# A change to a kernel

A Trainium2 kernel in raw Bass for eight cores. Each change is traced through the code before it is run; then its result is given, and at the end why.

## The inputs

From the reference program:

~~~python
kernel_name = 'mk_recurrent_d1_jaxref_2048_cb9241'
def setup_inputs(seed: int = 0):
    np.random.seed(seed)
    _w = jnp.asarray
    def _L0_attn_setup():
        import jax, jax.numpy as jnp
        import numpy as np
        B, L, DM, H, N = (4, 4096, 2048, 32, 128)
        HD = DM // H
        key = jax.random.key(seed)
        ks = jax.random.split(key, 6)
        x = jax.random.normal(ks[0], (B, L, DM), dtype=jnp.float32)
        Wx = jax.random.normal(ks[1], (DM, 2 * N + H), dtype=jnp.float32) * 0.02
        Wg = jax.random.normal(ks[2], (DM, DM), dtype=jnp.float32) * 0.02
        bg = jnp.zeros((DM,), dtype=jnp.float32)
        Wo = jax.random.normal(ks[3], (DM, DM), dtype=jnp.float32) * 0.02
        A = -1.0 + 0.1 * jax.random.normal(ks[4], (H, N), dtype=jnp.float32)
        Dp = jnp.ones((H,), dtype=jnp.float32)
        return {'x': x, 'Wx': Wx, 'Wg': Wg, 'bg': bg, 'Wo': Wo, 'A': A, 'Dp': Dp}
    _L0_attn_in = _L0_attn_setup()
    def _L0_ffn_setup():
        import jax, jax.numpy as jnp
        import numpy as np
        DIM = 2048
        INNER = 8192
        EPS_RMS = 1e-06
        EPS_Q = 1e-05
        def simple_rms_norm(x, dim):
            rms = jnp.sqrt(jnp.mean(x * x, axis=-1, keepdims=True) + EPS_RMS)
            return x / rms * dim ** (-0.5)
        def activation_quant(x):
            scale = 127.0 / jnp.clip(jnp.max(jnp.abs(x), axis=-1, keepdims=True), EPS_Q)
            return jnp.clip(jnp.round(x * scale), -128, 127) / scale
        def weight_quant(w):
            return jnp.sign(w) * jnp.mean(jnp.abs(w))
        def bit_linear(x, w, b, dim_in):
            x_norm = simple_rms_norm(x, dim_in)
            x_q = activation_quant(x_norm)
            w_q = weight_quant(w)
            return jnp.einsum('bsd,od->bso', x_q, w_q) + b
        key = jax.random.key(seed)
        k1, k2, k3, k4, k5 = jax.random.split(key, 5)
        bound1 = 1.0 / np.sqrt(DIM)
        bound2 = 1.0 / np.sqrt(INNER)
        return {'x': jax.random.normal(k1, (4, 2048, DIM), dtype=jnp.float32), 'w1': jax.random.uniform(k2, (INNER, DIM), jnp.float32, -bound1, bound1), 'b1': jax.random.uniform(k3, (INNER,), jnp.float32, -bound1, bound1), 'w2': jax.random.uniform(k4, (DIM, INNER), jnp.float32, -bound2, bound2), 'b2': jax.random.uniform(k5, (DIM,), jnp.float32, -bound2, bound2)}
    _L0_ffn_in = _L0_ffn_setup()
    _d = {
        "L0_attn_x": _L0_attn_in["x"],
        "L0_attn_Wx": _L0_attn_in["Wx"],
        "L0_attn_Wg": _L0_attn_in["Wg"],
        "L0_attn_bg": _L0_attn_in["bg"],
        "L0_attn_Wo": _L0_attn_in["Wo"],
        "L0_attn_A": _L0_attn_in["A"],
        "L0_attn_Dp": _L0_attn_in["Dp"],
        "L0_ffn_w1": _L0_ffn_in["w1"],
        "L0_ffn_b1": _L0_ffn_in["b1"],
        "L0_ffn_w2": _L0_ffn_in["w2"],
        "L0_ffn_b2": _L0_ffn_in["b2"],
    }
    _x0 = _d["L0_attn_x"]
    _d["L0_attn_x"] = jax.random.normal(jax.random.fold_in(jax.random.key(seed), 1), (4, 2048, 2048), dtype=_x0.dtype)
    del _x0
    return _d
~~~

## The kernel

This version passes the check below. Parts that the changes do not touch are left out, as marked.

~~~python
import numpy as np
import ml_dtypes
from contextlib import ExitStack
import concourse.bass as bass
import concourse.mybir as mybir
from concourse.bass_utils import run_bass_kernel_spmd
F32 = mybir.dt.float32
BF16 = mybir.dt.bfloat16
I32 = mybir.dt.int32
AF = mybir.ActivationFunctionType
ALU = mybir.AluOpType
AX = mybir.AxisListType
B_, T, D = 4, 2048, 2048
H, N, HD = 32, 128, 64
INNER = 8192
TOWN = 1024
NCORES = 8
SQD = float(np.sqrt(D))
MAGIC = 12582912.0
def build_program():
# ... lines 21 to 28 left out
    Wo_hbm = dram("Wo", [D, D], F32)
# ... lines 30 to 32 left out
    b1B_hbm = dram("b1B", [128, INNER], F32)
# ... lines 34 to 42 left out
    s_hbm = dram("ssc", [32, 128, 512], F32, "Internal")
    al2_hbm = dram("al2sc", [1, 128], F32, "Internal")
# ... lines 45 to 68 left out
    def turn_of(n):
        return own_turn(n) if own_turn(n) is not None else other_turn(n)
# ... lines 71 to 74 left out
        return n - U0 if U0 <= n < U0 + 64 else None
    def weigh_of(n):
# ... lines 77 to 82 stand in the diff
            ORDER1.append((sign_of(n), True, True))
        if resum_of(n) is not None:
# ... lines 85 to 88 left out
    PLACE1 = {q: i for i, (q, sg, _) in enumerate(ORDER1) if sg}
    REPLACE1 = {q: i for i, (q, sg, _) in enumerate(ORDER1) if not sg}
# ... lines 91 to 103 left out
    with ExitStack() as ctx:
        base = nc.sbuf_base
        base = (base + 31) // 32 * 32
        def sb(name, at, cols, dt):
            return nc.alloc_sbuf_tensor_at(name, [128, cols], dt, offset=base + at)
        KB = 1024
        ls = sb("ls", 0, 48, F32)
        magic = sb("magic", 192, 1, F32)
        qsm = sb("qsm", 256, 128, F32)
        eyeb = sb("eyeb_t", 768, 128, BF16)
        At = sb("At_t", 1024, 32, F32)
        Dpc = sb("Dpc_t", 1152, 16, F32)
# ... lines 116 to 128 stand in the diff
        w1f = [sb("w1f0", 102 * KB, 2048, F32), sb("w1f1", 110 * KB, 2048, F32), sb("w1f2", 62 * KB, 2048, F32)]
        ev1 = [sb(f"ev1_{i}", (22 + 2 * i) * KB, 512, F32) for i in range(4)]
        k1T = sb("k1T", 30 * KB, 16 * TOWN, BF16)
        xnT_ow = sb("xnT_ow", 70 * KB, 16 * TOWN, BF16)
        xo = [sb(f"xo{i}", (166 + 8 * i) * KB, D, F32) for i in range(3)]
        xno = [sb(f"xno{L}", (134 + 4 * L) * KB, D, BF16) for L in range(8)]
        xnT_ot = sb("xnT_ot", 134 * KB, 16 * TOWN, BF16)
        xt = [sb(f"xt{i}", (166 + 8 * i) * KB, D, F32) for i in range(2)]
        xnb = [sb(f"xnb{i}", (182 + 4 * i) * KB, D, BF16) for i in range(2)]
        vq = sb("vq", 190 * KB, D, F32)
        k1b = [sb(f"k1b{i}", (198 + 4 * i) * KB, D, BF16) for i in range(2)]
        WxB = sb("WxB", 190 * KB, 16 * 320, BF16)
        eB = sb("eB", 166 * KB, T, F32)
        Cfm = sb("Cfm", 174 * KB, TOWN, F32)
        bsel = sb("bsel_t", 178 * KB, H * 128, BF16)
        selst = sb("selst_t", 186 * KB, 16 * 128, BF16)
        ehl = sb("ehl", 201 * KB, T, BF16)
        d_t = [sb(f"d{i}", (134 + 4 * i) * KB, TOWN, F32) for i in range(6)]
        a_t = [sb("a0", 158 * KB, TOWN, F32), sb("a1", 162 * KB, TOWN, F32), sb("a2", 190 * KB, TOWN, F32)]
# ... lines 148 to 168 stand in the diff
        xin = [sb(f"xin{i}", (134 + 2 * i) * KB, 512, F32) for i in range(4)]
        sin8 = [sb(f"sin8_{i}", (6 + 2 * i) * KB, 512, F32) for i in range(8)]
        xin8 = [sb(f"xin8_{i}", (22 + 2 * i) * KB, 512, F32) for i in range(4)]
        pm = ctx.enter_context(nc.psum_tensor("pm", [128, 4096], F32))
        pmb = pm.bitcast(BF16)
        def S(name):
            return ctx.enter_context(nc.semaphore(name))
        const_in, eye_in, ones_set, exp_set = S("const_in"), S("eye_in"), S("ones_set"), S("exp_set")
# ... lines 177 to 180 left out
        magic_set, q1a_done = S("magic_set"), S("q1a_done")
# ... lines 182 to 187 left out
        ev1_dve, ev1_act = S("ev1_dve"), S("ev1_act")
        s1_out = [S(f"s1_out{i}") for i in range(4)]
        al_v, al_p = S("al_dve"), S("al_pe")
# ... lines 191 to 193 left out
        pu_done, dm_done, ln_done, ex_done, dd_done = S("pu_done"), S("dm_done"), S("ln_done"), S("ex_done"), S("dd_done")
        sc_done, yp_done, py_done = S("sc_done"), S("yp_done"), S("py_done")
# ... lines 196 to 202 stand in the diff
        q1_done, q2_done, tp_done, tev_done = S("q1_done"), S("q2_done"), S("tp_done"), S("tev_done")
        wo_in = [S(f"wo_in{i}") for i in range(2)]
        wo_done, sev_done = S("wo_done"), S("sev_done")
        s_out = [S(f"s_out{i}") for i in range(3)]
# ... lines 207 to 210 left out
        al2_v, al2_out, al2_in = S("al2_dve"), S("al2_out"), S("al2_in")
# ... lines 212 to 219 left out
        def bank(b):
            return pm[:, b * 512:(b + 1) * 512]
        def bank_bf(b):
            return pmb[:, b * 1024:(b + 1) * 1024]
# ... lines 224 to 237 left out
            return c if c < 3 else (3, 4, 0)[c % 3]
        def wg_ready(c):
# ... lines 240 to 247 stand in the diff
            if L < 3:
                return xh_in[L], 16
# ... lines 250 to 253 left out
            return xo[L % 3] if L < 8 else xt[L % 2]
        def normed_tile(L):
# ... lines 256 to 265 stand in the diff
            return bank_bf(b).rearrange("p (k t) -> p k t", k=8)
        @block.sync
        def _(e):
            def x_first(L):
                e.dma_start(out=xo[L][:], in_=x_hbm[TOWN + L * 128:TOWN + (L + 1) * 128, :]).then_inc(xh_in[L], 16)
            for i, (q, sign, summed) in enumerate(ORDER1):
# ... lines 272 to 278 left out
                        e.wait_ge(resum1, RESUMS1[i - 3])
                e.dma_start(out=w1f[i % 3][:], in_=w1_hbm[q]).then_inc(w1_in[i % 3], 16)
# ... lines 281 to 293 stand in the diff
            e.wait_ge(z_done, 32)
            def b2_load(db):
                e.dma_start(out=b2B[db % 2][:], in_=b2B_hbm[:, db * 512:(db + 1) * 512]).then_inc(b2_in[db % 2], 16)
            def final_loads(v):
                db, t = v // 8, v % 8
                if v in (8, 16):
                    e.wait_ge(fz_done, v)
                    b2_load(db + 1)
# ... lines 302 to 312 left out
                e.dma_start(out=s_place(v)[:], in_=s_hbm[v]).then_inc(s_ready(v)[0], 16)
# ... lines 314 to 324 left out
            for i in range(PLACE2[48]):
# ... lines 326 to 329 left out
                if i == 8:
                    e.wait_ge(q2_done, 64)
                    for j in range(3):
                        e.wait_ge(s_out[j], 16 * (11, 11, 10)[j])
# ... lines 334 to 344 left out
        def _(e):
            e.dma_start(out=eyeb[:], in_=eyeb_hbm).then_inc(eye_in, 16)
# ... lines 347 to 353 left out
            def resum(q):
                i = REPLACE1[q]
                e.wait_ge(*w1_ready(i))
                e.activation(out=w1f[i % 3][:], in_=w1f[i % 3][:], func=AF.Abs,
                             accum_out=aw1[:, q:q + 1]).then_inc(resum1, 1)
# ... lines 359 to 370 left out
            def normed(L):
# ... lines 372 to 378 left out
                e.activation(out=normed_tile(L)[:], in_=x_tile(L)[:], func=AF.Identity, scale=ls[:, o + 10:o + 11],
                             bias=ls[:, o + 12:o + 13]).then_inc(xn_done, 1)
# ... lines 381 to 421 left out
            def project(p):
# ... lines 423 to 427 left out
                e.activation(out=eB[:, c0:c0 + 512], in_=bank(6), func=AF.Exp).then_inc(eB_set, 1)
# ... lines 429 to 431 left out
                if idx < 2:
                    e.activation(out=etmp[:64], in_=bank(7)[:64], func=AF.Exp, bias=maskc[:64, 0:1]).then_inc(e_set, 1)
                else:
                    e.activation(out=etmp[:64], in_=bank(7)[:64], func=AF.Exp).then_inc(e_set, 1)
            def unit(r):
                h, d, a = r // 2, d_t[r % 6], a_t[r % 3]
                e.wait_ge(dm_done, r + 1)
                e.activation(out=d[:], in_=d[:], func=AF.Ln, bias=1.0).then_inc(ln_done, 1)
# ... lines 440 to 444 left out
                e.activation(out=d[:], in_=d[:], func=AF.Square).then_inc(dd_done, 1)
            for n in range(NE, 128):
# ... lines 447 to 451 left out
                if p is not None:
                    project(p)
                if r is not None:
                    unit(r)
                if sign_of(n) is not None:
                    sign1(sign_of(n))
                if resum_of(n) is not None:
                    resum(resum_of(n))
# ... lines 460 to 500 stand in the diff
                    e.wait_ge(mx_done, 4 * t + 4)
                    if t == 4:
                        e.wait_ge(magic_set, 1)
                    for c in (1, 3):
                        rc = row[:, c * 2048:(c + 1) * 2048]
                        e.wait_ge(sq2_done, 4 * t + 4)
# ... lines 507 to 515 stand in the diff
            for db in range(4):
                for q in range(16 * db + 3, min(64, 16 * db + 19)) if db else range(2, 19):
                    i = PLACE2[q]
                    e.wait_ge(*w2_ready(i))
                    if q < 4:
                        e.wait_ge(q2_done, 64)
# ... lines 522 to 527 left out
                if db < 3:
                    for t in range(1, 8, 2):
                        v = 8 * db + t
                        e.wait_ge(f2_done, f2_tile_end(db, t))
                        if v >= 8:
                            e.wait_ge(S2_out[v % 8], 16 * (v // 8))
                        else:
                            for i in range(2):
                                e.wait_ge(s_out[i], 16 * 11)
                        e.activation(out=zb8[v % 8][:], in_=bank(t), func=AF.Copy).then_inc(ev2_act, 1)
# ... lines 538 to 540 left out
        def _(e):
            ns = 0
            e.memset(onesf[:], 1.0).then_inc(ones_set, 1)
            def abs_sum1(q):
                i = PLACE1[q]
                e.wait_ge(*w1_ready(i))
                e.reduce_sum(out=aw1[:, q:q + 1], in_=w1f[i % 3][:], axis=AX.X, apply_absolute_value=True).then_inc(abs1, 1)
            def evict1(n):
                if n % 2 == 0:
# ... lines 550 to 552 left out
                    e.tensor_copy(ev1[n % 4][:], bank(n % 4)).then_inc(ev1_dve, 1)
            def evict_xn(L):
# ... lines 555 to 557 left out
                e.tensor_copy(by_chunks(xnT_ow if L < 8 else xnT_ot, L % 8, 1), src_bank(5)).then_inc(evx_d, 1)
            def moments(L):
                o = 24 * (L % 2)
                e.wait_ge(*xl_ready(L))
                for j in range(4):
                    e.bn_stats(out=bnb[:, 6 * j:6 * j + 6], in_=x_tile(L)[:, j * 512:(j + 1) * 512]).then_inc(bn_done, 1)
# ... lines 564 to 566 left out
                e.bn_aggr(out=ls[:, o + 4:o + 6], in_=bnb[:]).then_inc(bn_done, 1)
                e.wait_ge(bn_done, 5 * L + 5)
            for L in range(8):
# ... lines 570 to 573 left out
                e.tensor_scalar(out=c_(7), in0=c_(5), scalar1=1e-5, scalar2=None, op0=ALU.add).then_inc(pin_done, 1)
                e.tensor_scalar(out=c_(8), in0=c_(5), scalar1=1.0 + 1e-6, scalar2=1e-11, op0=ALU.mult,
                                op1=ALU.add).then_inc(pin_done, 1)
# ... lines 577 to 613 left out
            def other_bias(L):
                o = 24 * (L % 2)
                e.wait_ge(pw_done, L + 1)
                e.scalar_tensor_tensor(out=ls[:, o + 12:o + 13], in0=ls[:, o + 4:o + 5], scalar=-1.0,
                                       in1=ls[:, o + 10:o + 11], op0=ALU.mult, op1=ALU.mult).then_inc(nb_done, 1)
            def project(p):
# ... lines 620 to 625 left out
                if idx >= 2:
                    e.wait_ge(pC_done, p + 1)
                    e.tensor_copy(Cfm[:, p * 512:(p + 1) * 512], bank(6)).then_inc(C_set, 1)
            def product(r):
# ... lines 630 to 639 left out
                e.tensor_mul(d_t[r % 6][:], eB[:, half * TOWN:(half + 1) * TOWN], pm[:, 2048:3072]).then_inc(dm_done, 1)
            def scan(r):
# ... lines 642 to 646 left out
                e.tensor_tensor_scan(out=d[:], data0=a_t[r % 3][:], data1=d[:],
                                     initial=d_t[(r - 1) % 6][:, TOWN - 1:TOWN] if r % 2 else 0.0,
                                     op0=ALU.mult, op1=ALU.add).then_inc(sc_done, 1)
# ... lines 650 to 655 left out
            for n in range(NE, 128):
# ... lines 657 to 668 left out
                if weigh_of(n) is not None:
                    weigh(weigh_of(n))
                if turn_of(n) is not None:
                    evict_xn(turn_of(n))
                if sign_of(n) is not None:
                    abs_sum1(sign_of(n))
# ... lines 675 to 709 stand in the diff
                e.reduce_sum(out=hs[:, 9:10], in_=hs[:, 0:4], axis=AX.X).then_inc(hst, 1)
                e.wait_ge(hst, 6 * t + 2)
                e.tensor_scalar(out=hs[:, 11:12], in0=hs[:, 9:10], scalar1=1.0, scalar2=1e-6 * INNER,
                                op0=ALU.mult, op1=ALU.add).then_inc(hst, 1)
                e.wait_ge(pw2_done, t + 1)
                e.tensor_scalar(out=a1col[:, 8 + t:9 + t], in0=hs[:, 8:9], scalar1=hs[:, 10:11], scalar2=1e-5,
                                op0=ALU.mult, op1=ALU.max).then_inc(hst, 1)
                e.wait_ge(hst, 6 * t + 4)
                e.reciprocal(out=hs[:, 12:13], in_=a1col[:, 8 + t:9 + t]).then_inc(hst, 1)
                e.wait_ge(hst, 6 * t + 5)
# ... lines 720 to 739 stand in the diff
                    q = ORDER2[i][0]
                    e.wait_ge(*w2_ready(i))
                    e.reduce_sum(out=aw1[:, 64 + q:65 + q], in_=w2f[i % 3][:], axis=AX.X,
                                 apply_absolute_value=True).then_inc(abs2, 1)
# ... lines 744 to 750 stand in the diff
                    if v >= 8:
                        e.wait_ge(S2_out[v % 8], 16 * (v // 8))
                    else:
                        for i in range(2):
# ... lines 755 to 763 stand in the diff
                e.wait_ge(si_done, v + 1)
# ... lines 765 to 770 left out
            for v in range(32):
                db, t = v // 8, v % 8
                e.wait_ge(b2_in[db % 2], 16 * (db // 2 + 1))
# ... lines 774 to 780 left out
                e.scalar_tensor_tensor(out=zb[v % 6][:], in0=src, scalar=a1col[:, 16 + t:17 + t],
                                       in1=b2B[db % 2][:], op0=ALU.mult, op1=ALU.add).then_inc(fz_done, 1)
# ... lines 783 to 790 left out
        def _(e):
            def group1(n):
                ib, t = GROUPS[n]
                if n >= 4:
                    e.wait_ge((ev1_dve, ev1_act)[n % 2], n // 2 - 1)
# ... lines 796 to 847 left out
            def spread(r):
# ... lines 849 to 852 left out
                else:
                    e.wait_ge(dm_done, r)
# ... lines 855 to 858 left out
            def y_sum(h):
# ... lines 860 to 863 left out
                for tc in range(2):
                    m = e.matmul(bank(6 + tc)[:64], onehot[:, 31 - h:95 - h],
                                 d_t[(2 * h + 1) % 6][:, tc * 512:(tc + 1) * 512], start=(h == 0), stop=(h == H - 1))
                m.then_inc(py_done, 1)
            def gate(c):
                e.wait_ge(*wg_ready(c))
                if c == 0:
                    e.wait_ge(ev1_dve, 64)
                    e.wait_ge(ev1_act, 64)
# ... lines 873 to 895 stand in the diff
                    e.wait_ge(const_in, 16 * 5)
                if turn_of(n) is not None:
                    turn(turn_of(n))
                if p is not None:
                    project(p)
                if r is not None:
                    spread(r)
                if ysum_of(n) is not None:
                    y_sum(ysum_of(n))
                group1(n)
# ... lines 906 to 943 stand in the diff
                    e.wait_ge(tev_done, 64)
                    e.wait_ge(sev_done, 32)
                elif g == 0:
                    e.wait_ge((ev2_dve, ev2_act)[t % 2], 4 * (db - 1) + t // 2 + 1)
                for c in range(4):
                    ic = 4 * g + c
                    m = e.matmul(bank(t), k2T[t][:, ic * 128:(ic + 1) * 128], sg2[q % 4][:, c * 512:(c + 1) * 512],
# ... lines 951 to 961 left out
        def _(e):
# ... lines 963 to 965 left out
            e.memset(pexp[:], -0.5).then_inc(exp_set, 1)
            e.memset(magic[:], MAGIC).then_inc(magic_set, 1)
            for L in range(16):
# ... lines 969 to 975 left out
                e.tensor_tensor(out=ls[:, o + 10:o + 10 + w], in0=ls[:, o + 7:o + 7 + w], in1=pexp[:, 0:w],
                                op=ALU.pow).then_inc(pw_done, 1)
# ... lines 978 to 997 left out
            e.dma_start(out=selst[:64], in_=sel_hbm).then_inc(sel_in, 16)
# ... lines 999 to 1006 left out
            e.wait_ge(yp_done, 32)
# ... lines 1008 to 1019 stand in the diff
                wg_load(c)
# ... lines 1021 to 1037 stand in the diff
                    e.wait_ge((ev2_dve, ev2_act)[t % 2], 4 * db + t // 2 + 1)
                    e.dma_start(out=S2_hbm[v], in_=zb8[v % 8][:]).then_inc(S2_out[v % 8], 16)
# ... lines 1040 to 1043 left out
            spill(0)
            spill(1)
# ... lines 1046 to 1052 stand in the diff
            for q in range(51, 64):
                w2_load(PLACE2[q])
    return nc
def host_inputs(full):
    x = np.asarray(full["L0_attn_x"], np.float32)
    Wx = np.asarray(full["L0_attn_Wx"], np.float32)
    WxP = np.concatenate([Wx[:, :N], Wx[:, 2 * N:], Wx[:, 2 * N:], Wx[:, N:2 * N]], axis=1)
# ... lines 1060 to 1071 left out
    Dpc = np.ascontiguousarray(np.repeat(Dp, HD).reshape(16, 128).T)
    bgc = np.ascontiguousarray(bg.reshape(16, 128).T)
    w1blk = np.ascontiguousarray(w1.reshape(16, 512, 4, 4, 128).transpose(0, 2, 4, 3, 1)).reshape(64, 128, 2048)
    w2blk = np.ascontiguousarray(w2.reshape(4, 512, 16, 4, 128).transpose(0, 2, 4, 3, 1)).reshape(64, 128, 2048)
    b1B = np.ascontiguousarray(np.broadcast_to(b1, (128, INNER)))
# ... lines 1077 to 1080 left out
    selst = np.zeros((64, 16, 128), ml_dtypes.bfloat16)
# ... lines 1082 to 1090 left out
    eyeb = np.eye(128).astype(ml_dtypes.bfloat16)
# ... lines 1092 to 1117 left out
~~~

## The check

Each version is built for the chip and then run in the instruction-level simulator with its race detector on. The run must end, and the outputs must be finite and agree with the reference within bounds. A version can fail by a data race, a semaphore race, a deadlock, NaN or inf, wrong values, a read of memory that it has not written, or a refusal by the build. The simulator fills memory that was never written with NaN and refuses most reads of bytes that still belong to an earlier tile.

## Change 1, to the kernel above

~~~diff
--- before.py
+++ after.py
@@ -77,6 +77,18 @@
         return (n - U0 - 4) // 2 if n >= U0 + 4 and (n - U0) % 2 == 0 else None
     def ysum_of(n):
         return (n - U0 - 6) // 2 if n >= U0 + 6 and (n - U0) % 2 == 0 else None
+    ROW_DVE = [0] + [2 * c for c in range(1, 16)]
+    ROW_ACT = [0, 1, 3, 6, 8, 8, 10, 14, 18, 20, 22, 24, 24, 28, 32, 36]
+    TURN_MID = {7: (0, 0), 8: (0, 2), 14: (1, 1), 15: (1, 3)}
+    TURN_END = {7: (0, 1), 8: (0, 3), 13: (1, 0), 14: (1, 2)}
+    def wo_ahead(t):
+        return {2: range(0, 5), 3: range(7, 14), 4: range(16, 23), 5: range(25, 32)}.get(t, range(0))
+    def wo_between(t, j):
+        return {(2, 0): 5, (2, 2): 6, (3, 0): 14, (3, 2): 15, (4, 0): 23, (4, 2): 24}.get((t, j))
+    WO_GELU = {(3, 1): (5, 6), (3, 3): (7, 8), (4, 1): (14, 15), (4, 3): (16, 17), (5, 1): (23, 24), (5, 3): (25, 26)}
+    WO_SQUARE = {2: (0, 1), 3: (9, 10), 4: (18, 19), 5: (27, 28, 29, 30, 31)}
+    WO_TURN = {(2, 3): (2, 3), (2, 7): (4,), (3, 1): (11,), (3, 3): (12,), (3, 7): (13,), (4, 1): (20,), (4, 3): (21,),
+               (4, 7): (22,)}
     ORDER1 = [(q, True, False) for q in range(16)]
     for n in range(NE, 128):
         if sign_of(n) is not None:
@@ -116,13 +128,13 @@
         bgc = sb("bgc_t", 1216, 16, F32)
         onehot = sb("onehot_t", 1280, 95, F32)
         a1col = sb("a1col", 1664, 24, F32)
-        alphas = sb("alphas", 1760, 96, F32)
-        aw1 = sb("aw1", 2176, 128, F32)
-        onesf = sb("onesf", 2688, 128, F32)
-        hs = sb("hs", 3200, 24, F32)
-        maskc = sb("maskc_t", 3328, 1, F32)
-        pexp = sb("pexp", 3360, 2, F32)
-        bnb = sb("bnb", 3392, 24, F32)
+        alphas = sb("alphas", 1760, 4, F32)
+        aw1 = sb("aw1", 206 * KB, 128, F32)
+        onesf = sb("onesf", 206 * KB + 512, 128, F32)
+        hs = sb("hs", 207 * KB + 512, 24, F32)
+        maskc = sb("maskc_t", 207 * KB + 608, 1, F32)
+        pexp = sb("pexp", 207 * KB + 640, 2, F32)
+        bnb = sb("bnb", 207 * KB + 672, 24, F32)
         etmp = sb("etmp", 4 * KB, 512, F32)
         sl = [sb("sl0", 6 * KB, 16 * 512, BF16), sb("sl1", 118 * KB, 16 * 512, BF16),
               sb("sl2", 70 * KB, 16 * 512, BF16), sb("sl3", 86 * KB, 16 * 512, BF16)]
@@ -148,21 +160,19 @@
         yhl = sb("yhl", 194 * KB, TOWN, BF16)
         WgB = [sb("WgB0", 196 * KB, 2048, BF16), sb("WgB1", 150 * KB, 2048, BF16), sb("WgB2", 154 * KB, 2048, BF16),
                sb("WgB3", 201 * KB, 2048, BF16), sb("WgB4", 190 * KB, 2048, BF16)]
-        gt = sb("gt", 134 * KB, TOWN, F32)
-        sf = sb("sf", 138 * KB, TOWN, F32)
+        sf = sb("sf", 2 * KB, TOWN, F32)
         yfB = sb("yfB", 158 * KB, 16 * TOWN, BF16)
         b1B = sb("b1B_t", 6 * KB, INNER, F32)
         row = sb("row", 102 * KB, INNER, F32)
-        k2c = [sb(f"k2c{i}", (134 + 2 * i) * KB, 1024, BF16) for i in range(2)]
-        sev = [sb("sev0", 138 * KB, 512, F32), sb("sev1", 140 * KB, 512, F32), sb("sev2", 4 * KB, 512, F32)]
-        WoB = [sb("WoB0", 142 * KB, 16 * 512, BF16), sb("WoB1", 190 * KB, 16 * 512, BF16)]
-        k2T = ([sb(f"k2T{i}", (38 + 16 * i) * KB, INNER, BF16) for i in range(4)]
-               + [sb("k2T4", 158 * KB, INNER, BF16), sb("k2T5", 174 * KB, INNER, BF16),
-                  sb("k2T6", 142 * KB, INNER, BF16), sb("k2T7", 190 * KB, INNER, BF16)])
+        k2c = [sb(f"k2c{i}", (134 + 2 * i) * KB, 1024, BF16) for i in range(4)]
+        sqd = sb("sqd", 134 * KB, 2048, BF16)
+        sev = [sb("sev0", 140 * KB, 512, F32), sb("sev1", 2 * KB, 512, F32), sb("sev2", 4 * KB, 512, F32)]
+        WoB = [sb(f"WoB{i}", at * KB, 16 * 256, BF16) for i, at in enumerate((142, 150, 190, 198))]
+        k2T = [sb(f"k2T{t}", at * KB, INNER, BF16) for t, at in enumerate((38, 54, 70, 86, 142, 158, 174, 190))]
         w2f = [sb(f"w2f{i}", (6 + 8 * i) * KB, 2048, F32) for i in range(3)]
         sg2 = [sb(f"sg2_{i}", at * KB, 2048, BF16) for i, at in enumerate((30, 34, 102, 106))]
         b2B = [sb(f"b2B{i}", (118 + 2 * i) * KB, 512, F32) for i in range(2)]
-        al2B = sb("al2B", 3584, 128, F32)
+        al2B = sb("al2B", 207 * KB, 128, F32)
         zb8 = [sb(f"zb8_{i}", (126 + 2 * i) * KB, 512, F32) for i in range(8)]
         zb = [sb(f"zb{i}", at * KB, 512, F32) for i, at in enumerate((110, 112, 114, 116, 122, 124))]
         sin = [sb(f"sin{i}", (126 + 2 * i) * KB, 512, F32) for i in range(4)]
@@ -196,7 +206,6 @@
         yhi_set, ylo_set = S("yhi_set"), S("ylo_set")
         wg_in = [S(f"wg_in{i}") for i in range(3)]
         pg_done, pyb_done, gt_done, sf_done, yf_done = S("pg_done"), S("pyb_done"), S("gt_done"), S("sf_done"), S("yf_done")
-        b1_in = S("b1_in")
         row_in = [S(f"row_in{i}") for i in range(4)]
         z_done, ge_done, sq2_done, mx_done = S("z_done"), S("ge_done"), S("sq2_done"), S("mx_done")
         hst, pw2_done = S("row_stat"), S("pw2_done")
@@ -240,8 +249,8 @@
             return wg_in[c % 3], 16 * (c // 3 + 1)
         def gate_banks(c):
             return pm[:, 3072:4096] if c % 2 else pm[:, 0:1024]
-        def spread_banks(c):
-            return pm[:, 2048:3072] if c % 2 else pm[:, 1024:2048]
+        def spread_banks():
+            return pm[:, 1024:2048]
         def sl_of(ib):
             return sl[ib] if ib < 4 else sl[ib % 2]
         def xl_ready(L):
@@ -256,10 +265,12 @@
             return xno[L] if L < 8 else xnb[L % 2]
         def w1_ready(i):
             return w1_in[i % 3], 16 * (i // 3 + 1)
-        def wo_of(t):
-            return range((0, 10, 18, 25, 32)[min(t, 4)], (10, 18, 25, 32, 32)[min(t, 4)])
+        def wo_place(p):
+            return WoB[p] if p < 2 else WoB[2 + p % 2]
         def wo_bank(u):
             return bank((0, 1, 2, 3, 6, 7)[u % 6])
+        def k2c_place(n):
+            return k2c[n % 4] if n < 16 else k2c[n % 3]
         def by_chunks(dst, i, half):
             return dst.rearrange("p (k t) -> p k t", k=16)[:, 8 * half:8 * half + 8, i * 128:(i + 1) * 128]
         def src_bank(b):
@@ -281,13 +292,15 @@
             e.wait_ge(f1_done, 128)
             for i in range(4):
                 e.wait_ge(s1_out[i], 16 * 32)
-            e.dma_start(out=b1B[:], in_=b1B_hbm).then_inc(b1_in, 16)
             e.wait_ge(sgn1, 64)
             e.wait_ge(abs1, 48)
             e.wait_ge(resum1, 16)
             for t in range(8):
                 for c in range(4):
-                    if t >= 1:
+                    if t == 0:
+                        e.dma_start(out=b1B[:, c * 2048:(c + 1) * 2048],
+                                    in_=b1B_hbm[:, c * 2048:(c + 1) * 2048]).then_inc(row_in[c], 16)
+                    else:
                         e.wait_ge(q2_done, 8 * (t - 1) + 2 * c + 2)
                     e.dma_start(out=row[:, c * 2048:(c + 1) * 2048].rearrange("p (b i) -> p b i", b=4),
                                 in_=S1_hbm[t, 4 * c:4 * c + 4].rearrange("b p i -> p b i")).then_inc(row_in[c], 16)
@@ -460,41 +473,65 @@
                 if turn_of(n) is not None:
                     evict_xn(turn_of(n))
                 evict1(n)
-            for c in range(16):
-                e.wait_ge(pg_done, c + 1)
-                if c >= 1:
-                    e.wait_ge(yf_done, c)
-                e.activation(out=gt[:], in_=gate_banks(c), func=AF.Sigmoid, bias=bgc[:, c:c + 1]).then_inc(gt_done, 1)
             def wo_evict(u):
                 e.wait_ge(wo_done, u + 1)
                 if u >= 3:
                     e.wait_ge(s_out[u % 3], 16 * (u // 3))
                 e.activation(out=sev[u % 3][:], in_=wo_bank(u), func=AF.Copy).then_inc(sev_done, 1)
                 e.wait_ge(sev_done, u + 1)
-                e.dma_start(out=s_hbm[u], in_=sev[u % 3][:]).then_inc(s_out[u % 3], 16)
-            for t in range(8):
-                us = list(wo_of(t))
+                p, t = u // 4, 2 * (u % 4)
+                e.dma_start(out=s_hbm[8 * (p // 2) + t:8 * (p // 2) + t + 2, :, 256 * (p % 2):256 * (p % 2) + 256
+                                      ].rearrange("t p c -> p t c"),
+                            in_=sev[u % 3].rearrange("p (t c) -> p t c", t=2)).then_inc(s_out[u % 3], 16)
+            def gelu(t, c):
+                rc = row[:, c * 2048:(c + 1) * 2048]
+                e.wait_ge(z_done, 4 * t + c + 1)
+                e.activation(out=rc, in_=rc, func=AF.Gelu).then_inc(ge_done, 1)
+            def square(t, c):
+                n = 4 * t + c
+                e.wait_ge(ge_done, n + 1)
+                if n >= 1:
+                    e.wait_ge(sq2_done, n)
+                if c == 0 and t >= 1:
+                    e.wait_ge(hst, 6 * t)
+                if c == 0 and t >= 2:
+                    e.wait_ge(tp_done, 8 * t)
+                e.activation(out=k2T[t][:, 0:2048] if t < 2 else sqd[:], in_=row[:, c * 2048:(c + 1) * 2048],
+                             func=AF.Square, accum_out=hs[:, c:c + 1]).then_inc(sq2_done, 1)
+            def evict_k2(t, p):
+                n = 8 * t + p
+                if p == 0 and t == 4:
+                    e.wait_ge(wo_done, 8)
+                if p == 0 and t == 5:
+                    e.wait_ge(wo_done, 32)
+                e.wait_ge(tp_done, n + 1)
+                e.activation(out=k2T[t][:, p * 1024:(p + 1) * 1024], in_=bank_bf(4 + n % 2), func=AF.Copy).then_inc(tev_done, 1)
+            def row_step(j):
+                t, i = j // 16, j % 16
+                if i < 4:
+                    gelu(t, i)
+                elif i < 8:
+                    square(t, i - 4)
+                else:
+                    evict_k2(t, i - 8)
+            for c in range(16):
+                e.wait_ge(pg_done, c + 1)
+                e.activation(out=gate_banks(c), in_=gate_banks(c), func=AF.Sigmoid, bias=bgc[:, c:c + 1]).then_inc(gt_done, 1)
+                for j in range(ROW_ACT[c - 1] if c else 0, ROW_ACT[c]):
+                    row_step(j)
+            for t in range(2, 8):
                 for c in range(4):
-                    n = 4 * t + c
-                    rc = row[:, c * 2048:(c + 1) * 2048]
-                    e.wait_ge(z_done, n + 1)
-                    e.activation(out=rc, in_=rc, func=AF.Gelu).then_inc(ge_done, 1)
+                    if t > 2:
+                        gelu(t, c)
+                    for u in WO_GELU.get((t, c), ()):
+                        wo_evict(u)
                 for c in range(4):
-                    n = 4 * t + c
-                    e.wait_ge(ge_done, n + 1)
-                    if n >= 1:
-                        e.wait_ge(sq2_done, n)
-                    if c == 0 and t >= 1:
-                        e.wait_ge(hst, 6 * t)
-                    if c == 0 and t == 4:
-                        e.wait_ge(wo_done, 32)
-                    e.activation(out=k2T[t][:, 0:2048], in_=row[:, c * 2048:(c + 1) * 2048], func=AF.Square,
-                                 accum_out=hs[:, c:c + 1]).then_inc(sq2_done, 1)
+                    square(t, c)
                 if t == 7:
                     for q in range(2):
                         e.wait_ge(w2_in[q], 16)
                         e.activation(out=sg2[q][:], in_=w2f[q][:], func=AF.Sign).then_inc(sgn2, 1)
-                for u in us:
+                for u in WO_SQUARE.get(t, ()):
                     wo_evict(u)
                 if t >= 4:
                     e.wait_ge(hst, 6 * t + 6)
@@ -507,9 +544,9 @@
                         e.activation(out=rc, in_=rc, func=AF.Identity, scale=hs[:, 13:14],
                                      bias=magic[:, 0:1]).then_inc(q1a_done, 1)
                 for p in range(8):
-                    n = 8 * t + p
-                    e.wait_ge(tp_done, n + 1)
-                    e.activation(out=k2T[t][:, p * 1024:(p + 1) * 1024], in_=bank_bf(4 + n % 2), func=AF.Copy).then_inc(tev_done, 1)
+                    evict_k2(t, p)
+                    for u in WO_TURN.get((t, p), ()):
+                        wo_evict(u)
             def silu(v):
                 e.wait_ge(fz_done, v + 1)
                 e.activation(out=zb[v % 6][:], in_=zb[v % 6][:], func=AF.Silu).then_inc(si_done, 1)
@@ -675,35 +712,21 @@
                 evict1(n)
             e.wait_ge(abs1, 48)
             e.wait_ge(resum1, 16)
-            e.reduce_sum(out=alphas[:, 82:83], in_=aw1[:, 0:64], axis=AX.X).then_inc(al_v, 1)
+            e.reduce_sum(out=alphas[:, 2:3], in_=aw1[:, 0:64], axis=AX.X).then_inc(al_v, 1)
             e.wait_ge(py_done, 32)
             e.tensor_copy(yhl[:64], pm[:64, 3072:4096]).then_inc(yhi_set, 1)
             e.wait_ge(yhi_set, 1)
             e.tensor_sub(yhl[32:64], pm[32:64, 3072:4096], yhl[32:64]).then_inc(ylo_set, 1)
-            for c in range(16):
-                e.wait_ge(pyb_done, c + 1)
-                if c >= 1:
-                    e.wait_ge(yf_done, c)
-                e.scalar_tensor_tensor(out=sf[:], in0=xnT_ow[:, c * TOWN:(c + 1) * TOWN], scalar=Dpc[:, c:c + 1],
-                                       in1=spread_banks(c), op0=ALU.mult, op1=ALU.add).then_inc(sf_done, 1)
-                e.wait_ge(sf_done, c + 1)
-                e.wait_ge(gt_done, c + 1)
-                e.tensor_mul(yfB[:, c * TOWN:(c + 1) * TOWN], sf[:], gt[:]).then_inc(yf_done, 1)
-            e.wait_ge(al_p, 1)
-            e.tensor_scalar(out=a1col[:, 0:8], in0=qsm[:, 64:72], scalar1=bank(4)[:, 0:1],
-                            scalar2=1.0 / (127.0 * INNER * D * SQD), op0=ALU.mult, op1=ALU.mult).then_inc(al_v, 1)
-            e.wait_ge(al_v, 2)
-            e.wait_ge(b1_in, 16)
-            for t in range(8):
-                for c in range(4):
-                    rc = row[:, c * 2048:(c + 1) * 2048]
-                    e.wait_ge(row_in[c], 16 * (t + 1))
-                    e.scalar_tensor_tensor(out=rc, in0=rc, scalar=a1col[:, t:t + 1], in1=b1B[:, c * 2048:(c + 1) * 2048],
-                                           op0=ALU.mult, op1=ALU.add).then_inc(z_done, 1)
-                for c in range(4):
-                    e.wait_ge(ge_done, 4 * t + c + 1)
-                    e.reduce_max(out=hs[:, 4 + c:5 + c], in_=row[:, c * 2048:(c + 1) * 2048], axis=AX.X,
-                                 apply_absolute_value=True).then_inc(mx_done, 1)
+            def z_step(t, c):
+                rc = row[:, c * 2048:(c + 1) * 2048]
+                e.wait_ge(row_in[c], 16 * (t + 2))
+                e.scalar_tensor_tensor(out=rc, in0=rc, scalar=a1col[:, t:t + 1], in1=b1B[:, c * 2048:(c + 1) * 2048],
+                                       op0=ALU.mult, op1=ALU.add).then_inc(z_done, 1)
+            def largest(t, c):
+                e.wait_ge(ge_done, 4 * t + c + 1)
+                e.reduce_max(out=hs[:, 4 + c:5 + c], in_=row[:, c * 2048:(c + 1) * 2048], axis=AX.X,
+                             apply_absolute_value=True).then_inc(mx_done, 1)
+            def row_factors(t):
                 e.wait_ge(mx_done, 4 * t + 4)
                 e.reduce_max(out=hs[:, 8:9], in_=hs[:, 4:8], axis=AX.X).then_inc(hst, 1)
                 e.wait_ge(sq2_done, 4 * t + 4)
@@ -720,20 +743,50 @@
                 e.tensor_scalar(out=hs[:, 13:14], in0=hs[:, 12:13], scalar1=127.0, scalar2=hs[:, 10:11],
                                 op0=ALU.mult, op1=ALU.mult).then_inc(hst, 1)
                 e.wait_ge(hst, 6 * t + 6)
-                for c in range(4):
-                    rc = row[:, c * 2048:(c + 1) * 2048]
-                    if t >= 4 and c % 2:
-                        e.wait_ge(q1a_done, 2 * (t - 4) + c // 2 + 1)
-                    else:
-                        e.tensor_scalar(out=rc, in0=rc, scalar1=hs[:, 13:14], scalar2=MAGIC, op0=ALU.mult,
-                                        op1=ALU.add).then_inc(q1_done, 1)
-                        e.wait_ge(q1_done, 4 * t + c + 1 if t < 4 else 16 + 2 * (t - 4) + c // 2 + 1)
-                    for p in range(2):
-                        n = 8 * t + 2 * c + p
-                        if n >= 2:
-                            e.wait_ge(tp_done, n - 1)
-                        e.tensor_scalar(out=k2c[p][:], in0=row[:, (2 * c + p) * 1024:(2 * c + p + 1) * 1024],
-                                        scalar1=MAGIC, scalar2=None, op0=ALU.subtract).then_inc(q2_done, 1)
+            def rounding(t, c):
+                rc = row[:, c * 2048:(c + 1) * 2048]
+                if t >= 4 and c % 2:
+                    e.wait_ge(q1a_done, 2 * (t - 4) + c // 2 + 1)
+                else:
+                    e.tensor_scalar(out=rc, in0=rc, scalar1=hs[:, 13:14], scalar2=MAGIC, op0=ALU.mult,
+                                    op1=ALU.add).then_inc(q1_done, 1)
+                    e.wait_ge(q1_done, 4 * t + c + 1 if t < 4 else 16 + 2 * (t - 4) + c // 2 + 1)
+                for p in range(2):
+                    n = 8 * t + 2 * c + p
+                    if n >= 16:
+                        e.wait_ge(tp_done, n - 2)
+                    elif n >= 4:
+                        e.wait_ge(tp_done, n - 3)
+                    e.tensor_scalar(out=k2c_place(n)[:], in0=row[:, (2 * c + p) * 1024:(2 * c + p + 1) * 1024],
+                                    scalar1=MAGIC, scalar2=None, op0=ALU.subtract).then_inc(q2_done, 1)
+            def row_step(j):
+                t, i = j // 13, j % 13
+                if i < 4:
+                    z_step(t, i)
+                elif i < 8:
+                    largest(t, i - 4)
+                elif i == 8:
+                    row_factors(t)
+                else:
+                    rounding(t, i - 9)
+            for c in range(16):
+                e.wait_ge(pyb_done, c + 1)
+                if c >= 1:
+                    e.wait_ge(yf_done, c)
+                e.scalar_tensor_tensor(out=sf[:], in0=xnT_ow[:, c * TOWN:(c + 1) * TOWN], scalar=Dpc[:, c:c + 1],
+                                       in1=spread_banks(), op0=ALU.mult, op1=ALU.add).then_inc(sf_done, 1)
+                e.wait_ge(sf_done, c + 1)
+                e.wait_ge(gt_done, c + 1)
+                e.tensor_mul(yfB[:, c * TOWN:(c + 1) * TOWN], sf[:], gate_banks(c)).then_inc(yf_done, 1)
+                if c == 0:
+                    e.wait_ge(al_p, 1)
+                    e.tensor_scalar(out=a1col[:, 0:8], in0=qsm[:, 64:72], scalar1=bank(4)[:, 0:1],
+                                    scalar2=1.0 / (127.0 * INNER * D * SQD), op0=ALU.mult, op1=ALU.mult).then_inc(al_v, 1)
+                    e.wait_ge(al_v, 2)
+                for j in range(ROW_DVE[c - 1] if c else 0, ROW_DVE[c]):
+                    row_step(j)
+            for j in range(ROW_DVE[15], 13 * 8):
+                row_step(j)
             done = 0
             for db in range(3):
                 for i in sums_upto(16 * db + 18)[done:]:
@@ -744,7 +797,7 @@
                     done += 1
                 if db == 2:
                     e.wait_ge(abs2, 64)
-                    e.reduce_sum(out=alphas[:, 81:82], in_=aw1[:, 64:128], axis=AX.X).then_inc(al2_v, 1)
+                    e.reduce_sum(out=alphas[:, 1:2], in_=aw1[:, 64:128], axis=AX.X).then_inc(al2_v, 1)
                 for t in range(0, 8, 2):
                     v = 8 * db + t
                     e.wait_ge(f2_done, f2_tile_end(db, t))
@@ -755,9 +808,9 @@
                             e.wait_ge(s_out[i], 16 * 11)
                     e.tensor_copy(zb8[v % 8][:], bank(t)).then_inc(ev2_dve, 1)
             e.wait_ge(al2_in, 16)
-            e.reduce_sum(out=alphas[:, 83:84], in_=al2B[:], axis=AX.X).then_inc(al2_v, 1)
+            e.reduce_sum(out=alphas[:, 3:4], in_=al2B[:], axis=AX.X).then_inc(al2_v, 1)
             e.wait_ge(al2_v, 2)
-            e.tensor_scalar(out=a1col[:, 16:24], in0=a1col[:, 8:16], scalar1=alphas[:, 83:84],
+            e.tensor_scalar(out=a1col[:, 16:24], in0=a1col[:, 8:16], scalar1=alphas[:, 3:4],
                             scalar2=1.0 / (127.0 * INNER * D), op0=ALU.mult, op1=ALU.mult).then_inc(al2_v, 1)
             e.wait_ge(al2_v, 3)
             def times_s(v):
@@ -873,23 +926,34 @@
                 elif c == 1:
                     e.wait_ge(ylo_set, 1)
                 else:
-                    e.wait_ge(gt_done, c - 1)
+                    e.wait_ge(yf_done, c - 1)
                 for k in range(16):
                     for tc in range(2):
                         m = e.matmul(gate_banks(c)[:, tc * 512:(tc + 1) * 512], WgB[wg_place(c)][:, k * 128:(k + 1) * 128],
                                      xnT_ow[:, k * TOWN + tc * 512:k * TOWN + (tc + 1) * 512],
                                      start=(k == 0), stop=(k == 15))
+                    if k == 7 and c in TURN_MID:
+                        turn_rows(*TURN_MID[c])
                 m.then_inc(pg_done, 1)
                 if c == 0:
                     e.wait_ge(ylo_set, 1)
-                elif c == 1:
-                    e.wait_ge(dm_done, 64)
                 else:
-                    e.wait_ge(sf_done, c - 1)
+                    e.wait_ge(sf_done, c)
                 for tc in range(2):
-                    m = e.matmul(spread_banks(c)[:, tc * 512:(tc + 1) * 512], selst[:64, c * 128:(c + 1) * 128],
+                    m = e.matmul(spread_banks()[:, tc * 512:(tc + 1) * 512], selst[:64, c * 128:(c + 1) * 128],
                                  yhl[:64, tc * 512:(tc + 1) * 512], start=True, stop=True)
                 m.then_inc(pyb_done, 1)
+            def turn_rows(t, j):
+                for n in (8 * t + 2 * j, 8 * t + 2 * j + 1):
+                    e.wait_ge(q2_done, n + 1)
+                    if n >= 2:
+                        e.wait_ge(tev_done, n - 1)
+                    if n == 0:
+                        e.wait_ge(al_v, 2)
+                    for k in range(8):
+                        m = e.transpose(bank_bf(4 + n % 2)[:, k * 128:(k + 1) * 128], k2c_place(n)[:, k * 128:(k + 1) * 128],
+                                        eyeb[:])
+                    m.then_inc(tp_done, 1)
             for n in range(NE, 128):
                 p, r = proj_step(n), unit_of(n)
                 if n == NE:
@@ -906,38 +970,34 @@
             y_sum(31)
             for c in range(16):
                 gate(c)
-            e.wait_ge(sf_done, 16)
-            e.wait_ge(al_v, 1)
-            e.wait_ge(ones_set, 1)
-            e.matmul(bank(4)[:, 0:1], onesf[:], alphas[:, 82:83], start=True, stop=True).then_inc(al_p, 1)
+                if c == 0:
+                    e.wait_ge(al_v, 1)
+                    e.wait_ge(ones_set, 1)
+                    e.wait_ge(dm_done, 64)
+                    e.matmul(bank(4)[:, 0:1], onesf[:], alphas[:, 2:3], start=True, stop=True).then_inc(al_p, 1)
+                if c in TURN_END:
+                    turn_rows(*TURN_END[c])
             def wo_group(u):
-                db, t = u // 8, u % 8
-                if u == 0:
-                    e.wait_ge(ev1_dve, 64)
-                    e.wait_ge(ev1_act, 64)
+                p = u // 4
                 if u == 0:
                     e.wait_ge(yf_done, 16)
-                if t == 0:
-                    e.wait_ge(wo_in[db % 2], 16 * (db // 2 + 1))
+                if u % 4 == 0:
+                    e.wait_ge(wo_in[p % 2], 16 * (p // 2 + 1))
                 if u >= 6:
                     e.wait_ge(sev_done, u - 5)
-                for k in range(16):
-                    m = e.matmul(wo_bank(u), yfB[:, k * TOWN + t * 128:k * TOWN + (t + 1) * 128],
-                                 WoB[db % 2][:, k * 512:(k + 1) * 512], start=(k == 0), stop=(k == 15))
+                for h in range(2):
+                    t = 2 * (u % 4) + h
+                    for k in range(16):
+                        m = e.matmul(wo_bank(u)[:, h * 256:(h + 1) * 256], yfB[:, k * TOWN + t * 128:k * TOWN + (t + 1) * 128],
+                                     wo_place(p)[:, k * 256:(k + 1) * 256], start=(k == 0), stop=(k == 15))
                 m.then_inc(wo_done, 1)
-            for t in range(8):
-                for u in wo_of(t):
+            for t in range(2, 8):
+                for u in wo_ahead(t):
                     wo_group(u)
-                for p in range(8):
-                    n = 8 * t + p
-                    e.wait_ge(q2_done, n + 1)
-                    if n >= 2:
-                        e.wait_ge(tev_done, n - 1)
-                    if n == 0:
-                        e.wait_ge(al_v, 2)
-                    for k in range(8):
-                        m = e.transpose(bank_bf(4 + n % 2)[:, k * 128:(k + 1) * 128], k2c[p % 2][:, k * 128:(k + 1) * 128], eyeb[:])
-                    m.then_inc(tp_done, 1)
+                for j in range(4):
+                    turn_rows(t, j)
+                    if wo_between(t, j) is not None:
+                        wo_group(wo_between(t, j))
             def group2(q, t):
                 db, g = q // 16, q % 16
                 if q == 0:
@@ -1008,12 +1068,19 @@
             for c in (3, 4):
                 e.wait_ge(*wg_ready(c - 3))
                 wg_load(c)
-            def wo_load(db):
-                if db >= 2:
-                    e.wait_ge(wo_done, 8 * (db - 1))
-                e.dma_start(out=WoB[db % 2].rearrange("p (k c) -> p k c", k=16),
-                            in_=Wo_hbm[:, db * 512:(db + 1) * 512].rearrange("(k p) c -> p k c", p=128)
-                            ).then_inc(wo_in[db % 2], 16)
+            def wo_load(p):
+                if p >= 4:
+                    e.wait_ge(wo_done, 4 * (p - 1))
+                if p >= 2:
+                    e.wait_ge(wo_in[p % 2], 16 * (p // 2))
+                e.dma_start(out=wo_place(p).rearrange("p (k c) -> p k c", k=16),
+                            in_=Wo_hbm[:, p * 256:(p + 1) * 256].rearrange("(k p) c -> p k c", p=128)
+                            ).then_inc(wo_in[p % 2], 16)
+            def row_power(t):
+                e.wait_ge(hst, 6 * t + 3)
+                if t >= 1:
+                    e.wait_ge(pw2_done, t)
+                e.tensor_tensor(out=hs[:, 10:11], in0=hs[:, 11:12], in1=pexp[:, 0:1], op=ALU.pow).then_inc(pw2_done, 1)
             for c in range(5, 16):
                 e.wait_ge(pg_done, c - 2 if c >= 6 else 1)
                 e.wait_ge(*wg_ready(c - 3))
@@ -1021,17 +1088,22 @@
                 if c == 6:
                     e.wait_ge(py_done, 32)
                     wo_load(0)
+                    wo_load(1)
+                if c in (8, 14):
+                    row_power(c // 8)
             e.wait_ge(pg_done, 16)
             e.wait_ge(pyb_done, 16)
-            wo_load(1)
             wo_load(2)
-            for t in range(8):
-                e.wait_ge(hst, 6 * t + 3)
-                if t >= 1:
-                    e.wait_ge(pw2_done, t)
-                e.tensor_tensor(out=hs[:, 10:11], in0=hs[:, 11:12], in1=pexp[:, 0:1], op=ALU.pow).then_inc(pw2_done, 1)
-                if t == 0:
-                    wo_load(3)
+            wo_load(3)
+            row_power(2)
+            wo_load(4)
+            row_power(3)
+            wo_load(5)
+            row_power(4)
+            wo_load(6)
+            wo_load(7)
+            for t in range(5, 8):
+                row_power(t)
             def spill(db):
                 for t in range(8):
                     v = 8 * db + t
@@ -1046,7 +1118,7 @@
             for q in range(48, 51):
                 w2_load(PLACE2[q])
             e.wait_ge(al2_v, 1)
-            e.dma_start(out=al2_hbm.rearrange("o p -> p o"), in_=alphas[:, 81:82]).then_inc(al2_out, 16)
+            e.dma_start(out=al2_hbm.rearrange("o p -> p o"), in_=alphas[:, 1:2]).then_inc(al2_out, 16)
             e.wait_ge(al2_out, 16)
             e.dma_start(out=al2B[:], in_=al2_hbm.broadcast_to([128, 128])).then_inc(al2_in, 16)
             spill(2)
~~~

### Trace

1. The diff, hunk by hunk.
 - Tables: `ROW_DVE`, `ROW_ACT`, `TURN_MID`, `TURN_END` and the `WO_*` maps schedule row work for t=0, 1 inside the 16 gate steps.
 - Buffers: `alphas` shrinks to 4 columns. `aw1`, `onesf`, `al2B`, `hs`, `maskc`, `pexp` and `bnb` move to 206..207.75 KB. `sf` moves to 2 KB and `gt` goes. `k2c` becomes four places, `sqd` is new, `WoB` becomes four 8 KB places, and `k2T` is reordered.
 - `b1_in` goes; b1B is loaded in quarters on `row_in[c]`.
 - `spread_banks` is fixed at banks 2, 3; the helpers `wo_place` and `k2c_place` are new.
 - ACT: the sigmoid works in place in PSUM, with row steps interleaved. Wo units write pairs of row tiles of 256 columns.
 - DVE: row steps are interleaved after each gate; the alpha factor moves to c=0.
 - PE: new gate waits, `turn_rows` inside and between gates, new Wo grouping.
 - Pool: `wo_load` takes 8 pieces; `row_power(t)` replaces a plain loop over t.

2. Space. The highest end is `bnb` at 207*1024 + 672 + 96 = 212736 bytes above `base`. 208 KiB is 212992, so 256 bytes remain above it. The value of `nc.sbuf_base` is not printed, so the total cannot be taken further. Inside the block: aw1 206..206.5 KB, onesf to 207, al2B to 207.5, hs 512..608, maskc 608..612, pexp 640..648, bnb 672..768. None overlap, and the longest neighbour, `k2T[7]`, ends at 206 KB.

3. Does `sf` at 2..6 KB strike a live tile? The constants printed below it end at 1776 with `alphas`. `etmp` at 4..6 KB belongs to the projections, and DVE writes `sf` only after `e.wait_ge(py_done, 32)`. `sev1` and `sev2` lie over `sf` later, behind `wo_done`, which follows `yf_done` 16. No clash shows.

4. b1B and row loading. Sync waits for `f1_done` 128, all `s1_out`, `sgn1` 64, `abs1` 48 and `resum1` 16. Then for t=0 it sends a quarter of b1B and a quarter of row, both on `row_in[c]`. `z_step(0, c)` waits for 16*(0+2)=32, which needs all of both. For t=1 the next 16 follow `q2_done`, itself after the wait for 32, and `z_step(1, c)` waits for 48. Could one transfer's early increments satisfy 32? The total in flight is exactly 32, so no. The Trainium skill's DMA page says only the full count means landed, and the full count is what is awaited.

5. PSUM in the gates. `gate_banks` are banks 0, 1 for even c and 6, 7 for odd. Gate c≥2 waits for `yf_done` c-1, which covers the multiply of gate c-2, the last reader of that pair now that the sigmoid stays in PSUM. Spread c≥1 waits for `sf_done` c, so banks 2, 3 have been read for c-1. Gate 1 waits for `ylo_set`, which ends the reads of banks 6, 7. The alpha matmul in bank 4 waits for `dm_done` 64, the first transpose waits for `al_v` 2, and later ones for `tev_done` n-1. DVE's multiply has one PSUM input, `gate_banks(c)`, beside SBUF `sf`; that suits the PSUM page's limit of one. These orders hold.

6. DVE schedule. `ROW_DVE` is 0, 2, 4, ..., 30. After c=1 the steps are j=0, 1 (`z_step(0,0)`, `z_step(0,1)`); after c=2, j=2, 3; after c=3, j=4, 5 (`largest`); after c=4, j=6, 7; after c=5, j=8 is `row_factors(0)` and j=9 is `rounding(0,0)`. ACT, from `ROW_ACT`, has `gelu(0,0)` after c=1, j=1, 2 after c=2, j=3..5 after c=3 and j=6, 7 after c=4. All four gelus and squares are thus issued by c=4, and their `z_done` values 1..4 come from DVE by c=2. DVE can reach `row_factors(0)`.

7. `row_factors(0)`. It adds to `hst` with the reduce_max (1), the reduce_sum (2) and the tensor_scalar into `hs[:, 11:12]` (3). Then stands `e.wait_ge(pw2_done, t + 1)`, which is 1. Before that passes, `hst` cannot exceed 3. Who raises `pw2_done` to 1?

8. Only Pool's `row_power` carries `.then_inc(pw2_done, 1)` in the printed lines; the diff removes the old `for t in range(8)` loop that held it. Its calls are:
 - `if c in (8, 14): row_power(c // 8)` inside `for c in range(5, 16)`,
 - then `row_power(2)`, `row_power(3)`, `row_power(4)` and `for t in range(5, 8)`.
 By arithmetic, 8 // 8 = 1 and 14 // 8 = 1. Both calls in the loop are `row_power(1)`; `row_power(0)` is never issued.

9. Following the first call. At c=8 Pool has waited for `pg_done` 6, loaded WgB for 8, and enters `row_power(1)`: `e.wait_ge(hst, 6 * t + 3)` is `hst >= 9`, then `pw2_done >= 1`. `hst` stands at 3 and grows only on DVE, which waits for `pw2_done` 1. Even if Pool passed the first wait, the second demands 1 from an instruction that was never emitted before it. Each side waits on the other.

10. Could Pool or DVE get round it? DVE is in order, so the wait at c=5 also stops `yf_done` at 6 (indices 0..5). PE gate 6 waits for `yf_done` 5 and gate 7 for 6, so both start; mid gate 7, `turn_rows(0, 0)` waits for `q2_done` 1, which lies behind `rounding(0,0)`. PE stops there. Pool's `pg_done` 6 is reached, as gates 0..5 finish, so Pool does enter the call. Sync waits for `q2_done` 2 before t=1's row, so it stops too. ACT stops at `pg_done` or at `tp_done`. No path remains.

11. Remaining places, briefly. `WoB0` and `WoB1` at 142..158 KB are loaded at c=6, after `pg_done` 4 and `py_done` 32, so `WgB1` and `WgB2` (used by gates 1 and 2 only) and the `d_t` tiles are free. `WoB2` and `WoB3` follow `pg_done` 16 and `pyb_done` 16. `evict_k2(4, 0)` waits for `wo_done` 8, which ends the reads of `WoB0` and `WoB1`, and t=5 waits for 32 before overwriting yfB. None of these is reached in a harmful order before the stop. In `square(0, c)` the write into k2T[0] at 38 KB follows `f1_done` 128 through `row_in`, so k1T is finished with.

12. Forecast. The missing `row_power(0)` depends on no timing: `pw2_done` cannot become 1, DVE halts in row 0's factors at gate 5, and Pool halts at gate 8 waiting for `hst` 9. The accesses before that point are ordered in the printed lines, so a deadlock is expected first.

Verdict before the run: it deadlocks (chance of passing: 2 in 100).

### Result

The version deadlocked.

~~~text
DeadlockException: Deadlock detected!
simulate(): machine quiescent with 5 timeline(s) still parked — deadlock:
  Core 0: PL waits for DVE, DVE waits for PL.
  Core 0: PL is stuck at I-12909 (EventSemaphore, just before kernel.py:1083): row_stat (Sem178) is 3 and must be >= 9. DVE I-4153 (TensorScalarPtr, kernel.py:738) would add 1, but comes 1 instruction after I-4152, where DVE is stuck; 44 more instructions would add to it.
  Core 0: DVE is stuck at I-4152 (EventSemaphore, just before kernel.py:738): pw2_done (Sem179) is 0 and must be >= 1. PL I-12911 (TensorTensor, kernel.py:1083) would add 1, but comes 2 instructions after I-12909, where PL is stuck; 7 more instructions would add to it.
  Core 0: ACT is stuck at I-2173 (EventSemaphore, just before kernel.py:508): tp_done (Sem182) is 0 and must be >= 1. PE I-8638 (Matmult, kernel.py:954) would add 1, but comes 9 instructions after I-8629, where PE is stuck; 63 more instructions would add to it.
  Core 0: PE is stuck at I-8629 (EventSemaphore, just before kernel.py:954): q2_done (Sem181) is 0 and must be >= 1. DVE I-4161 (TensorScalarPtr, kernel.py:760) would add 1, but comes 9 instructions after I-4152, where DVE is stuck; 63 more instructions would add to it.
  Core 0: SP is stuck at I-461 (EventSemaphore, just before kernel.py:305): q2_done (Sem181) is 0 and must be >= 2. DVE I-4161 (TensorScalarPtr, kernel.py:760) would add 1, but comes 9 instructions after I-4152, where DVE is stuck; 63 more instructions would add to it.
~~~

## Trying a fix

Steps 7 to 10 found this. DVE stops at `pw2_done` 0 of 1 in row 0's factors; Pool, on `row_stat` 3 of 9, is inside `row_power(1)` from `c // 8` at c=8. The argument must be 0 at 8 and 1 at 14. The later calls give 2 to 7 once each.

~~~diff
--- before.py
+++ after.py
@@ -1091,5 +1091,5 @@
                     wo_load(1)
                 if c in (8, 14):
-                    row_power(c // 8)
+                    row_power(c // 14)
             e.wait_ge(pg_done, 16)
             e.wait_ge(pyb_done, 16)
~~~

8 // 14 is 0 and 14 // 14 is 1, so Pool waits for `hst` 3 and then 9. DVE reaches these after gates 5 and 11, while Pool needs only `pg_done` 6 and 12 and has already loaded WgB 8 and 14. The schedules of both rows and the Wo units recount without a cycle. The risk is a race in the new overlap of buffers, which the deadlock hid, or in left-out lines; no space is added. Chance of passing: 85 in 100.

The patched version passed the check.

The run confirms that the pair of calls was the only fault the check finds; it was not run on a chip. The patch cures it with no added wait and gives up no part of the change. The forecast's "Pool needs only `pg_done` 6 and 12" is false: `e.wait_ge(*wg_ready(c - 3))` also stands before both calls.

## Why change 1 failed

The rule comes from the code: two in-order queues deadlock when each waits for a count that the other would add only later. Before the change `for t in range(8)` began at row 0, whose pass waits for `hst` 3 and skips the wait for `pw2_done`. A chip would hang as well (not run): the Trainium skill's page on debugging hangs names unsatisfiable semaphore waits as a cause.

The trace in hindsight. The forecast was right. Step 8 decided it, and steps 7 and 9 gave the values that the message prints. Step 1's line on the tables is false in part: the `WO_*` maps have keys t=2 to 5 and place Wo work after the gates, and `ROW_DVE` (to 30, past 2 * 13 = 26) and `ROW_ACT` (to 36, past 2 * 16 = 32) also place row 2's `z_step` and `gelu` inside the gate steps; the forecast does not rest on this. One detail in step 5 is false: "later ones for `tev_done` n-1". The guard is `if n >= 2`, so n=1 has no such wait; its bank 5 is covered by PE's earlier `dm_done` 64. Step 10 left ACT open, "at `pg_done` or at `tp_done`": the message shows `tp_done`, in `evict_k2(0, 0)`, reached after gate 6 because `ROW_ACT[5]` is 8 and `ROW_ACT[6]` is 10. Step 2 could not close the space total, since `nc.sbuf_base` is not printed; the patched version was built and passed the check, which settles it.

To carry over. When a plain loop over rows is split into calls placed at chosen steps, evaluate each call's index expression and check that every row from 0 up is issued once, in the order in which its semaphore counts are awaited.
